# A change to a kernel

A Trainium2 kernel in raw Bass. Each change is traced through the code before it is run; then its result is given, and at the end why.

## The inputs

From the reference program:

~~~python
kernel_name = 'mk_adj_seq_d4_adj_r2_502f45'
~~~

The reference program's inputs, by name, type and shape:

~~~text
x: float32 [32, 256, 256]
adj: float32 [32, 256, 256]
L0_gnn_Wq: float32 [256, 256]
L0_gnn_bq: float32 [256]
L0_gnn_Wk: float32 [256, 256]
L0_gnn_bk: float32 [256]
L0_gnn_Wv: float32 [256, 256]
L0_gnn_bv: float32 [256]
L0_gnn_Wo: float32 [256, 256]
L0_gnn_bo: float32 [256]
L0_gnn_gamma: float32 [256]
L0_gnn_beta: float32 [256]
L1_gnn_W_q: float32 [256, 256]
L1_gnn_b_q: float32 [256]
L1_gnn_W_k: float32 [256, 256]
L1_gnn_b_k: float32 [256]
L1_gnn_W_v: float32 [256, 256]
L1_gnn_b_v: float32 [256]
L1_gnn_w_g: float32 [512]
L1_gnn_b_g: float32 []
L2_gnn_W_fc: float32 [256, 256]
L2_gnn_b_fc: float32 [256]
L2_gnn_w_q: float32 [256, 1]
L2_gnn_b_q: float32 [1]
L2_gnn_w_k: float32 [256, 1]
L2_gnn_b_k: float32 [1]
L3_gnn_Wq: float32 [256, 256]
L3_gnn_bq: float32 [256]
L3_gnn_Wk: float32 [256, 256]
L3_gnn_bk: float32 [256]
L3_gnn_Wv: float32 [256, 256]
L3_gnn_bv: float32 [256]
L3_gnn_Wo: float32 [256, 256]
L3_gnn_bo: float32 [256]
L3_gnn_gamma: float32 [256]
L3_gnn_beta: float32 [256]
~~~

## The kernel

This version passes the check below. Parts that the changes do not touch are left out, as marked.

~~~python
from contextlib import ExitStack
import concourse.bass as bass
from concourse import mybir
F32 = mybir.dt.float32
F32R = mybir.dt.float32r
BF16 = mybir.dt.bfloat16
ALU = mybir.AluOpType
ACT = mybir.ActivationFunctionType
AX_X = mybir.AxisListType.X
P = 128
LAYERS = 4
MHA_LAYERS = (0, 1, 3)
LN_LAYERS = (0, 3)
WT_LAYERS = (1, 3)
GAT = 2
GROUP = 8
RING = 6
NQK = 4
NVF = 4
NFP = 5
NLG = 4
LN_EPS = 1e-5
LOG_EPS = 1e-9
ADJ_MIN = 1e-8
MASKED = -1e30
KEPT = 1e38
NEG_BIG = -1e9
SLOPE = 0.01
K_LO, K_HI, Q_HI, Q_LO = range(4)
WEIGHTS = ("q0", "k0", "v0", "q1", "k1", "v1", "fc", "q3", "k3", "v3")
WIDER = ("v1", "fc")
PE, ACTE, DVE, POOL, SP = "pe", "act", "dve", "pool", "sp"
MHA_PLAN0 = {
    "T": {PE: [-0.473], ACTE: [-0.446], DVE: [-0.471]},
    "Q": {PE: [0.225], ACTE: [0.226], DVE: [0.227]},
    "P": {PE: [1.069], ACTE: [1.165], DVE: [1.986]},
    "V": {PE: [2.402], ACTE: [2.931], DVE: [2.849]},
# ... lines 38 to 47 left out
    "PC": {POOL: [4.559]},
}
MHA_PLAN1 = {
    "T": {PE: [-0.473], ACTE: [-0.446], DVE: [-0.471]},
    "Q": {PE: [0.225], ACTE: [0.226], DVE: [0.227]},
    "P": {PE: [1.069], ACTE: [1.165], DVE: [1.986]},
    "V": {PE: [2.402], ACTE: [2.931], DVE: [2.849]},
# ... lines 55 to 91 left out
    "Y": {DVE: [23.009], ACTE: [24.118], POOL: [23.516]},
}
FIRST_PLAN = {
    "LX": {SP: [-6.376]},
    "LR": {SP: [-4.102]},
    "PR": {POOL: [-3.153]},
}
LAST_PLAN = {
    "OUT": {SP: [24]},
}
GAT_PLAN = {
# ... lines 103 to 113 left out
PITCH = {0: (4, 4), 1: (4, 4), 2: (4.5, 4.5), 3: (4, 4)}
GAT_START, LAST_START = 15, 23
class Item:
    def __init__(self, group, layer, slot):
        self.group, self.l, self.slot = group, layer, slot
        self.batch = group * GROUP + slot
        self.mha, self.ln = layer in MHA_LAYERS, layer in LN_LAYERS
    def place(self, k, start, ahead):
        self.k, self.start = k, start
        self.mi = sum(i.mha for i in ahead)
        self.li = sum(i.ln for i in ahead)
        self.gi = sum(i.l == GAT for i in ahead)
        self.i0 = sum(i.l == 0 for i in ahead)
        self.i1 = sum(i.l == 1 for i in ahead)
        self.wi = sum(i.l in WT_LAYERS for i in ahead)
        self.ar = sum(i.l in (0, GAT) for i in ahead)
def all_items(batches):
    keyed = []
    for group in range(batches // GROUP):
        for layer, at in enumerate((0, GROUP, GAT_START, LAST_START)):
            for slot in range(GROUP):
                keyed.append((group, at + slot, layer, Item(group, layer, slot)))
    items = [x[-1] for x in sorted(keyed, key=lambda x: x[:3])]
    start = 0.0
    for k, i in enumerate(items):
        i.place(k, start, items[:k])
        start += PITCH[i.l][i.slot % 2]
    return items
# ... lines 142 to 151 left out
            at.append((-0.05 if n < 3 else 1.55 + (n - 3), 0, n, engine, "I", items[0]))
    at.sort(key=lambda x: x[:5])
    return {engine: [(stage, i, c) for _, _, c, e, stage, i in at if e == engine] for engine in (PE, ACTE, DVE, POOL, SP)}
GX_STAGES = {"T": "x", "Q": "q", "P": "k", "V": "v", "M": "m", "K": "kb", "W": "pt", "C": "av"}
def gnn_stack(nc, x, adj, adj_t, w, out):
    B, N, D = x.shape
    H, DH = 8, D // 8
    T = N // P
    C = D // P
    G = P // DH
    SCALE = 1.0 / float(DH) ** 0.5
    CH = C * T
    assert N == 2 * P and D == 2 * P
    items = all_items(B)
    order = schedule(items)
    mha = [i for i in items if i.mha]
    gats = [i for i in items if i.l == GAT]
    items_l0 = [i for i in items if i.l == 0]
    items_l1 = [i for i in items if i.l == 1]
    at = {(i.group, i.l, i.slot): i for i in items}
    gx_use, gx_list, sc_use, sc_list, ring_use, ring_list = {}, [], {}, [], {}, []
    pe_place = {(stage, i.k, c): n for n, (stage, i, c) in enumerate(order[PE])}
    def plan_gx(what, i):
        gx_use[what, i.k] = len(gx_list)
        gx_list.append((what, i))
    for stage, i, c in order[PE]:
        if stage == "V" and i.l == 1:
            plan_gx("va", i)
            plan_gx("vb", i)
        elif stage in GX_STAGES:
            plan_gx(GX_STAGES[stage], i)
            if stage == "P" and i.l == 1:
                plan_gx("ca", i)
        elif stage == "F":
            plan_gx("f", i)
        elif stage == "G":
            plan_gx(f"fp{c}", i)
        if stage in ("S", "E"):
            sc_use[stage, i.k, c] = len(sc_list)
            sc_list.append((stage, i, c))
        if stage == "E":
            for t in range(T):
                ring_use[i.k, T * c + t] = len(ring_list)
                ring_list.append((i, T * c + t))
    def in_order(one, other):
        assert pe_place[one] < pe_place[other], (one, other)
    for i in items:
        if i.k >= 2:
            j = items[i.k - 2]
            in_order(("V", j.k, 0) if j.mha else ("G", j.k, T - 1), ("T", i.k, 0))
    for n, i in enumerate(mha):
        if n >= NQK:
            in_order(("E", mha[n - NQK].k, C - 1), ("Q", i.k, 0))
        if n >= NVF:
# ... lines 206 to 211 left out
        j, d = ring_list[n]
        in_order(("A", j.k, d), ("E", i.k, c // T))
    for n, i in enumerate(items_l1[2:]):
        in_order(("S", items_l1[n].k, C - 1), ("P", i.k, 0))
    for n, i in enumerate(gats):
        if n >= NFP:
            in_order(("C", gats[n - NFP].k, 0), ("G", i.k, 0))
# ... lines 219 to 226 left out
    with ExitStack() as ctx:
        def sb(name, shape, dt=F32):
            return ctx.enter_context(nc.sbuf_tensor(name, shape, dt))
        def sem(name):
            return ctx.enter_context(nc.semaphore(name))
        def sbs(name, n, shape, dt=F32):
            return [sb(f"{name}{j}", shape, dt) for j in range(n)]
        def sems(name, n):
            return [sem(f"{name}{j}") for j in range(n)]
        gx = [ctx.enter_context(nc.psum_tensor(f"gx{j}", [P, 512], F32)) for j in range(2)]
        od = [ctx.enter_context(nc.psum_tensor(f"od{j}", [P, 512], F32)) for j in range(C)]
        sc = ctx.enter_context(nc.psum_tensor("sc", [P, G, T * N], F32))
        w_hi = {n: sb(f"wh_{n}", [P, C, D + 2 * (n in WIDER)], F32R) for n in WEIGHTS}
        w_lo = {n: sb(f"wl_{n}", [P, C, D + 2 * (n in WIDER)], F32R) for n in WEIGHTS}
        w_o = {l: sb(f"wo{l}", [P, C, D]) for l in LN_LAYERS}
        cr_hi, cr_lo = sb("cr_hi", [P, C, P], F32R), sb("cr_lo", [P, C, P], F32R)
        b_col = {n: sb(f"bc_{n}", [P, C]) for n in ("q0", "k0", "q1", "k1", "q3", "k3")}
        ln_row = {n: sb(f"lr_{n}", [P, D]) for n in ("g0", "g3", "e0", "e3")}
        fc_row = sb("fc_row", [P, D + 2])
        b_qk2 = sb("b_qk2", [P, 2])
        bg_row = sb("bg_row", [P, 2])
        eps_col = sb("eps_col", [P, 1])
        log_eps_col = sb("log_eps_col", [P, 1])
        row_sel = sb("row_sel", [P, 1])
        b_out = {l: sb(f"bo{l}", [P, D]) for l in MHA_LAYERS}
        ident_r = sb("ident_r", [P, P], F32R)
        ident = ident_r[:].bitcast(F32)
        ident_b = sb("ident_b", [P, P], BF16)
        ones_r = sb("ones_r", [P, P], F32R)
        ones = ones_r[:].bitcast(F32)
        pick = sb("pick", [P, C, P], F32R)
        xs = sb("xs", [P, GROUP, T, D])
        xt_hi = sbs("xt_hi", 2, [P, C, N], F32R)
        xt_lo = sbs("xt_lo", 2, [P, C, N], F32R)
        qk = sbs("qk", NQK, [P, 4, C, N], F32R)
        vf = sbs("vf", NVF, [P, T, D + 2])
# ... lines 263 to 266 left out
        negm = sbs("negm", 2, [P, C, T, G])
        negp = sbs("negp", 2, [P, T, P], F32R)
        m_rows = sbs("m_rows", 2, [P, N], F32R)
        c_rows = sbs("c_rows", 2, [P, N], F32R)
        gate_a = sbs("gate_a", 2, [P, T])
        rden = sbs("rden", C, [P, N])
        rden8 = sbs("rden8", C, [P, N // DH])
# ... lines 274 to 296 left out
        w_plain, w_first = sem("w_plain"), sem("w_first")
        w_hi_set, w_lo_set = sem("w_hi_set"), sem("w_lo_set")
        consts_set, cols_set, pick_set = sem("consts_set"), sem("cols_set"), sem("pick_set")
        rows_set, fc_set, cw_set = sem("rows_set"), sem("fc_set"), sem("cw_set")
        rep_set, folded, b_out_set, xb_set = sem("rep_set"), sem("folded"), sem("b_out_set"), sem("xb_set")
        gx_full = sems("gx_full", 2)
        s_full, e_full, av_done = sem("s_full"), sem("e_full"), sem("av_done")
        x_loaded, stored = sems("x_loaded", GROUP), sems("stored", GROUP)
        adjr_loaded, adjc_loaded = sems("adjr_loaded", 3), sems("adjc_loaded", 3)
        xt_hi_set, xt_lo_set = sem("xt_hi_set"), sem("xt_lo_set")
        qk_hi_set, qk_lo_set = sem("qk_hi_set"), sem("qk_lo_set")
        c_hi_set, c_lo_set, gate_set = sem("c_hi_set"), sem("c_lo_set"), sem("gate_set")
        v_set, set_aside, maxed, shifted, negp_set = sem("v_set"), sem("set_aside"), sem("maxed"), sem("shifted"), sem("negp_set")
        neg_hi_set, m_set, ident_set = sem("neg_hi_set"), sem("m_set"), sem("ident_set")
        exped, weighted = sem("exped"), sem("weighted")
# ... lines 312 to 319 left out
        def gx_of(what, i):
            return gx[gx_use[what, i.k] % 2]
        def gx_sem(what, i):
            return gx_full[gx_use[what, i.k] % 2]
        def gx_count(what, i):
            return gx_use[what, i.k] // 2 + 1
        def v_count(i):
            return i.mi + i.i1 + 1 + (i.l == 1)
        def gx_emptied(what, i):
            old, j = gx_list[gx_use[what, i.k] - 2]
            return {"x": (xt_lo_set, j.k + 1), "q": (qk_lo_set, 4 * j.mi + 2), "k": (qk_lo_set, 4 * j.mi + 4),
                    "ca": (c_lo_set, j.i1 + 1), "v": (v_set, v_count(j)), "va": (v_set, v_count(j) - 1), "vb": (v_set, v_count(j)), "m": (m_set, j.mi + 1),
                    "f": (f_set, j.mi + 1), "fp0": (fp_set, 2 * j.gi + 1), "fp1": (fp_set, 2 * j.gi + 2),
                    "kb": (lg_set, j.gi + 1), "pt": (p2t_set, j.gi + 1), "av": (x_gat_set, j.gi + 1)}[old]
        def sc_emptied(stage, i, c):
            old, j, d = sc_list[sc_use[stage, i.k, c] - 1]
            if old == "S":
                return (maxed, CH * j.mi + T * d + 1), (set_aside, C * j.mi + d + 1)
            return (exped, CH * j.mi + T * d + T),
        def x_ready(i):
            if i.l == 0:
                return x_loaded[i.slot], 16 * (i.group + 1)
            j = at[i.group, i.l - 1, i.slot]
            return (x_ln_set, j.li + 1) if j.ln else (f_set, j.mi + 1) if j.mha else (x_gat_set, j.gi + 1)
        def ring_slot(i, c):
            return ring_use[i.k, c] % RING
        def terms(hi_a, lo_a, hi_b, lo_b):
            return ((hi_a, hi_b), (hi_a, lo_b), (lo_a, hi_b))
        x_all = x.rearrange("b (t p) d -> b p t d", p=P)
        adj_all = adj.rearrange("b (t p) j -> b p t j", p=P)
        adj_t_all = adj_t.rearrange("b (t p) i -> b p t i", p=P)
        out_all = out.rearrange("b (t p) d -> b p t d", p=P)
        first_plain = [(b_col["q0"][:], w["bq0"]), (b_col["k0"][:], w["bk0"])]
# ... lines 353 to 360 left out
        plain += [(b_qk2[:, j:j + 1], w[n].to_broadcast([P, 1])) for j, n in enumerate(("bq2", "bk2"))]
        plain += [(bg_row[:], w["bg"].rearrange("k o -> o k").to_broadcast([P, 2]))]
        FC_STEPS = 2 * (C + 1) + 1
        CONSTS = 8
        ROW_STEPS = 11
        PICK_STEPS = 1 + 3 * G
        CW_STEPS = 2 * C
        block = ctx.enter_context(nc.Block())
        @block.sync
        def _(sp):
            def load_weight(n):
                name = WEIGHTS[n]
                sp.dma_start(staged[name][:, :, 0:D], w[name].rearrange("(c p) e -> p c e", p=P))\
                    .then_inc(w_raw[n], 16)
                if name == "v1":
                    sp.dma_start(staged[name][:, :, D:D + 2], w["g1"].rearrange("p (c k) -> p c k", c=C)).then_inc(w_raw[n], 16)
            rows_of = [a for a in items if a.l in (0, GAT)]
            for s, i, c in order[SP]:
                if s == "LX":
                    if i.k == GROUP - 1:
                        sp.wait_ge(w_lo_set, len(WEIGHTS))
                    if i.group:
                        sp.wait_ge(stored[i.slot], 16 * i.group)
                    sp.dma_start(xs[:, i.slot], x_all[i.batch]).then_inc(x_loaded[i.slot], 16)
                    if i.k == 0:
                        for dst, src in first_plain:
                            sp.dma_start(dst, src).then_inc(w_first, 16)
                        for n in range(3):
                            load_weight(n)
                elif s == "LR":
                    if i.ar >= 3:
                        j = rows_of[i.ar - 3]
                        if j.l == 0:
                            sp.wait_ge(mask_r_set, j.i0 + 1)
                        else:
                            sp.wait_ge(lg_set, j.gi + 1)
                    sp.dma_start(adj_r[i.ar % 3][:], adj_all[i.batch]).then_inc(adjr_loaded[i.ar % 3], 16)
                    if i.k == 0:
                        for dst, src in plain:
                            sp.dma_start(dst, src).then_inc(w_plain, 16)
                        for n in range(3, len(WEIGHTS)):
                            load_weight(n)
                elif s == "LC":
                    if i.mi >= 3:
                        j = mha[i.mi - 3]
                        if j.l == 0:
                            sp.wait_ge(masked_p, CH * j.i0 + CH)
                        else:
                            sp.wait_ge(weighted, CH * j.wi + CH)
                    sp.dma_start(adj_c[i.mi % 3][:], adj_t_all[i.batch]).then_inc(adjc_loaded[i.mi % 3], 16)
                elif s == "OUT":
                    sp.wait_ge(x_ln_set, i.li + 1)
                    sp.dma_start(out_all[i.batch], xs[:, i.slot]).then_inc(stored[i.slot], 16)
            for slot in range(GROUP):
                sp.wait_ge(stored[slot], 16 * (B // GROUP))
        @block.gpsimd
        def _(pool):
            pool.memset(eye0, 0.0).then_inc(consts_set, 1)
            pool.memset(ones, 1.0).then_inc(consts_set, 1)
            pool.memset(eps_col[:], LN_EPS).then_inc(consts_set, 1)
            pool.memset(log_eps_col[:], LOG_EPS).then_inc(consts_set, 1)
            pool.wait_ge(consts_set, 4)
            pool.affine_select(out=eye0, in_=eye0, compare_op=ALU.not_equal, fill=1.0, base=0,
                               pattern=[[-1, P]], channel_multiplier=1).then_inc(consts_set, 1)
            pool.wait_ge(consts_set, 5)
            pool.tensor_copy(ident_b[:], eye0).then_inc(consts_set, 1)
            for n in range(2):
                pool.memset(negp[n][:].bitcast(F32), 0.0).then_inc(consts_set, 1)
            pool.memset(cr_hi[:].bitcast(F32), 0.0).then_inc(rows_set, 1)
            pool.memset(cr_lo[:].bitcast(F32), 0.0).then_inc(rows_set, 1)
            pool.memset(row_sel[:], 0.0).then_inc(rows_set, 1)
            for g in range(G):
                pool.wait_ge(rows_set, 3 + g)
                pool.memset(row_sel[DH * g:DH * g + 2], -1.0).then_inc(rows_set, 1)
            pool.wait_ge(rows_set, 3 + G)
            for g in range(G):
                if g:
                    pool.wait_ge(rows_set, 3 + G + g)
                pool.memset(row_sel[DH * g:DH * g + 1], 0.0).then_inc(rows_set, 1)
            pool.wait_ge(rows_set, ROW_STEPS)
            flat_pick = pick[:].bitcast(F32)
            pool.memset(flat_pick, 0.0).then_inc(pick_set, 1)
            n = 1
            for rows, h, value in ((2, 0, 1.0), (4, 1, 1.0), (2, 1, 0.0)):
                for g in range(G):
                    pool.wait_ge(pick_set, n)
                    pool.memset(flat_pick[DH * g:DH * g + rows, h, :], value).then_inc(pick_set, 1)
                    n += 1
            pool.wait_ge(pick_set, PICK_STEPS)
# ... lines 450 to 454 left out
            def diagonal(buf):
                return buf[:].rearrange("p t (s n) -> p (t s) n", s=T)[:, 0:2 * T:T + 1, :]
            pool.wait_ge(ident_set, 1)
            eye = ident.unsqueeze(1).to_broadcast([P, T, P])
            for s, i, c in order[POOL]:
                if s == "PR":
# ... lines 461 to 469 left out
                    else:
                        pool.tensor_scalar(buf[:], buf[:], 1.0, -NEG_BIG, ALU.subtract, ALU.mult).then_inc(nb_set, 1)
                elif s == "XB":
                    if i.k == 0:
                        pool.wait_ge(b_out_set, 1)
                        pool.wait_ge(w_plain, 16 * len(plain))
                    pool.wait_ge(xt_lo_set, i.k + 1)
                    pool.tensor_tensor(xs[:, i.slot], xs[:, i.slot], b_out[i.l][:].unsqueeze(1).to_broadcast([P, T, D]), ALU.add)\
                        .then_inc(xb_set, 1)
                elif s == "PC":
                    buf = adj_c[i.mi % 3]
                    pool.wait_ge(adjc_loaded[i.mi % 3], 16 * (i.mi // 3 + 1))
                    if i.l == 0:
                        pool.tensor_tensor(diagonal(buf), diagonal(buf), eye, ALU.add).then_inc(eyed_c, 1)
                        pool.wait_ge(eyed_c, i.i0 + 1)
                        pool.tensor_scalar(buf[:], buf[:], 0.0, KEPT, ALU.is_gt, ALU.mult).then_inc(wt_set, 1)
                    elif i.l == 1:
# ... lines 487 to 505 left out
        def _(pe):
            def project(dst, stat, mov, first=True):
                for c in range(C):
                    for n, (st, mv_) in enumerate(terms(stat[0], stat[1], mov[0], mov[1])):
                        mm = pe.matmul(dst, st(c), mv_(c), start=(first and c == 0 and n == 0), stop=(c == C - 1 and n == 2))
                return mm
            def fold_biases():
                pe.wait_ge(w_plain, 16 * len(plain))
                pe.wait_ge(rep_set, C)
                for n, l in enumerate(LN_LAYERS):
                    dst = od[0][:, n * D:(n + 1) * D]
                    pe.matmul(dst, ones[0:1, :], bo_row[l], start=True, stop=False)
                    for h in range(C):
                        mm = pe.matmul(dst, bv_rep[l][:, h, :], w_o[l][:, h, :], start=False, stop=(h == C - 1))
                mm.then_inc(folded, 1)
            pe.wait_ge(consts_set, CONSTS)
            pe.wait_ge(ident_set, 1)
            for s, i, c in order[PE]:
# ... lines 524 to 534 left out
                elif s in "QP":
# ... lines 536 to 541 left out
                    if gx_use[what, i.k] >= 2:
                        pe.wait_ge(*gx_emptied(what, i))
                    wh, wl = w_hi[name], w_lo[name]
                    for m in range(C):
                        mm = project(gx_of(what, i)[:, m * N:(m + 1) * N],
                                     [lambda h, m=m: wh[:, h, m * P:(m + 1) * P],
                                      lambda h, m=m: wl[:, h, m * P:(m + 1) * P]],
                                     [lambda h: xh[:, h, :], lambda h: xl[:, h, :]])
                    mm.then_inc(gx_sem(what, i), 1)
                    if s == "P" and i.l == 1:
                        if newcomer:
                            pe.wait_ge(cw_set, CW_STEPS)
                        pe.wait_ge(*gx_emptied("ca", i))
                        project(gx_of("ca", i)[:, 0:N], [lambda h: cr_hi[:, h, :], lambda h: cr_lo[:, h, :]],
                                [lambda h: xh[:, h, :], lambda h: xl[:, h, :]]).then_inc(gx_sem("ca", i), 1)
                elif s == "V":
                    name = f"v{i.l}"
                    if newcomer:
                        pe.wait_ge(w_lo_set, WEIGHTS.index(name) + 1)
                    wh, wl = w_hi[name], w_lo[name]
                    if i.l != 1:
                        pe.wait_ge(*gx_emptied("v", i))
                    for t in range(T):
                        what = "v" if i.l != 1 else "vb" if t else "va"
# ... lines 566 to 576 left out
                elif s in "SE":
                    if i.k == 0 and s == "S" and c == 0:
                        fold_biases()
                    if c == 0:
                        if s == "S":
                            pe.wait_ge(qk_lo_set, 4 * i.mi + 4)
                            if i.l == 0:
                                pe.wait_ge(mask_r_set, i.i0 + 1)
                            if i.l == 1:
                                pe.wait_ge(c_lo_set, i.i1 + 1)
                        else:
                            pe.wait_ge(m_set, i.mi + 1)
                    if sc_use[s, i.k, c]:
                        for emptied in sc_emptied(s, i, c):
# ... lines 591 to 605 left out
                    for t in range(T):
# ... lines 607 to 612 left out
                        if extra is not None:
                            for g in range(G):
                                rows = slice(DH * g, DH * g + depth)
                                mm = pe.matmul(sc[:, g, t * N:(t + 1) * N], spread[rows, :], extra[rows, :],
                                               start=False, stop=True, skip_group_check=masked)
                    mm.then_inc(s_full if s == "S" else e_full, 1)
                elif s == "M":
                    pe.wait_ge(negp_set, i.mi + 1)
                    pe.wait_ge(*gx_emptied("m", i))
                    for n in range(T):
                        mm = pe.matmul(gx_of("m", i)[:, n * P:(n + 1) * P], negp[i.mi % 2][:, n, :], ident_r[:],
                                       start=True, stop=True)
                    mm.then_inc(gx_sem("m", i), 1)
                elif s == "A":
                    t, grp = c % T, c // T
# ... lines 628 to 674 left out
                    mm.then_inc(gx_sem("kb", i), 1)
# ... lines 676 to 683 left out
                    mm.then_inc(gx_sem("pt", i), 1)
# ... lines 685 to 693 left out
                    mm.then_inc(gx_sem("av", i), 1)
        @block.scalar
        def _(act):
            def split(n):
                name = WEIGHTS[n]
                act.wait_ge(w_raw[n], 32 if name == "v1" else 16)
                if name == "fc":
                    act.wait_ge(fc_set, FC_STEPS)
                act.activation(w_hi[name][:], staged[name][:, :, 0:D + 2 * (name in WIDER)], ACT.Copy,
                               scale=SCALE if name[0] == "q" else 1.0).then_inc(w_hi_set, 1)
            split(0)
            for s, i, c in order[ACTE]:
                newcomer = i.group == 0 and i.slot == 0
                if s == "I":
                    split(c)
                elif s == "T":
                    act.wait_ge(gx_sem("x", i), gx_count("x", i))
                    act.activation(xt_hi[i.k % 2][:].rearrange("p c n -> p (c n)"), gx_of("x", i)[:], ACT.Copy)\
                        .then_inc(xt_hi_set, 1)
                elif s in "QP" and i.mha:
                    what, slot = ("q", Q_HI) if s == "Q" else ("k", K_HI)
                    if newcomer:
                        act.wait_ge(cols_set, 1 if i.l == 0 else 3)
                        act.wait_ge(w_first, 32)
                    act.wait_ge(gx_sem(what, i), gx_count(what, i))
                    for h in range(C):
                        act.activation(qk[i.mi % NQK][:, slot, h, :], gx_of(what, i)[:, h * N:(h + 1) * N], ACT.Identity,
                                       bias=b_col[f"{what}{i.l}"][:, h:h + 1]).then_inc(qk_hi_set, 1)
                    if s == "P" and i.l == 1:
                        act.wait_ge(gx_sem("ca", i), gx_count("ca", i))
                        act.activation(c_rows[i.i1 % 2][:], gx_of("ca", i)[:, 0:N], ACT.Copy).then_inc(c_hi_set, 1)
                elif s == "V" and i.l == 1:
                    for t, what in enumerate(("va", "vb")):
                        act.wait_ge(gx_sem(what, i), gx_count(what, i))
                        act.activation(vf[i.mi % NVF][:, t, :], gx_of(what, i)[:, 0:D + 2], ACT.Copy).then_inc(v_set, 1)
                elif s == "V":
                    act.wait_ge(gx_sem("v", i), gx_count("v", i))
                    act.activation(vf[i.mi % NVF][:, :, 0:D], gx_of("v", i)[:].rearrange("p (t d) -> p t d", t=T), ACT.Copy)\
                        .then_inc(v_set, 1)
                elif s == "S":
                    act.wait_ge(s_full, C * i.mi + c + 1)
                    if i.mi or c:
                        act.wait_ge(maxed, CH * i.mi + T * c)
                    act.activation(aside[:], sc[:, 0:2, :], ACT.Copy).then_inc(set_aside, 1)
                elif s == "M":
                    act.wait_ge(gx_sem("m", i), gx_count("m", i))
                    act.activation(m_rows[i.mi % 2][:], gx_of("m", i)[:, 0:N], ACT.Copy)\
                        .then_inc(m_set, 1)
                elif s == "E":
                    if i.k == 0 and c == 0:
                        act.wait_ge(b_out_set, 1)
                        act.wait_ge(w_lo_set, len(WEIGHTS))
                    act.wait_ge(e_full, C * i.mi + c + 1)
                    for t in range(T):
# ... lines 748 to 775 left out
                    act.wait_ge(gx_sem("pt", i), gx_count("pt", i))
                    act.activation(buf[:, 512:1024], gx_of("pt", i)[:], ACT.Copy).then_inc(p2t_set, 1)
        @block.vector
        def _(dve):
            def split(n):
                name = WEIGHTS[n]
                dve.wait_ge(w_hi_set, n + 1)
                dve.scalar_tensor_tensor(out=w_lo[name][:], in0=staged[name][:, :, 0:D + 2 * (name in WIDER)],
                                         scalar=SCALE if name[0] == "q" else 1.0, in1=w_hi[name][:].bitcast(F32),
                                         op0=ALU.mult, op1=ALU.subtract).then_inc(w_lo_set, 1)
            def extend_fc():
                dve.wait_ge(w_raw[WEIGHTS.index("fc")], 16)
                ext = staged["fc"]
                n = 0
                for j in range(2):
                    for h in range(C):
                        dve.tensor_tensor_reduce(junk, ext[:, h, 0:D], w_qk2[:, j, :], 1.0, 0.0, ALU.mult, ALU.add,
                                                 ext[:, h, D + j:D + j + 1]).then_inc(fc_set, 1)
                        n += 1
                        dve.wait_ge(fc_set, n)
                    dve.tensor_tensor_reduce(junk, fc_row[:, 0:D], w_qk2[:, j, :], 1.0, 0.0, ALU.mult, ALU.add,
                                             fc_row[:, D + j:D + j + 1]).then_inc(fc_set, 1)
                    n += 1
                    dve.wait_ge(fc_set, n)
                dve.tensor_tensor(fc_row[:, D:D + 2], fc_row[:, D:D + 2], b_qk2[:], ALU.add).then_inc(fc_set, 1)
            def spread_rows():
                for dst, src in ((cr_hi, w_hi["v1"]), (cr_lo, w_lo["v1"])):
                    for h in range(C):
                        dve.tensor_copy(dst[:, h, :].rearrange("p (g r) -> p g r", g=G)[:, :, 0:2],
                                        src[:, h, D + 1:D + 2].bitcast(F32).unsqueeze(1).to_broadcast([P, G, 2])).then_inc(cw_set, 1)
            split(0)
            dve.wait_ge(consts_set, CONSTS)
            dve.wait_ge(rows_set, ROW_STEPS)
            dve.tensor_copy(ident_r[:], eye0).then_inc(ident_set, 1)
            for s, i, c in order[DVE]:
                if s == "I":
                    if c == 3:
                        dve.wait_ge(w_plain, 16 * len(plain))
                        for l in LN_LAYERS:
                            dve.tensor_copy(bv_rep[l], bv_col[l].unsqueeze(2).to_broadcast([P, C, P])).then_inc(rep_set, 1)
                    if c == WEIGHTS.index("fc"):
                        extend_fc()
                    split(c)
                    if c == WEIGHTS.index("v1"):
                        dve.wait_ge(w_lo_set, c + 1)
                        spread_rows()
                elif s == "T":
                    dve.wait_ge(xt_hi_set, i.k + 1)
                    dve.tensor_tensor(xt_lo[i.k % 2][:].rearrange("p c n -> p (c n)"), gx_of("x", i)[:],
                                      xt_hi[i.k % 2][:].bitcast(F32).rearrange("p c n -> p (c n)"), ALU.subtract)\
                        .then_inc(xt_lo_set, 1)
                elif s in "QP" and i.mha:
                    what, hi, lo = ("q", Q_HI, Q_LO) if s == "Q" else ("k", K_HI, K_LO)
                    for h in range(C):
                        if h == 0:
                            dve.wait_ge(qk_hi_set, 4 * i.mi + (2 if s == "Q" else 4))
                        dve.scalar_tensor_tensor(out=qk[i.mi % NQK][:, lo, h, :], in0=gx_of(what, i)[:, h * N:(h + 1) * N],
                                                 scalar=b_col[f"{what}{i.l}"][:, h:h + 1],
                                                 in1=qk[i.mi % NQK][:, hi, h, :].bitcast(F32),
                                                 op0=ALU.add, op1=ALU.subtract).then_inc(qk_lo_set, 1)
                    if s == "P" and i.l == 1:
                        dve.wait_ge(c_hi_set, i.i1 + 1)
                        rows = c_rows[i.i1 % 2]
                        dve.scalar_tensor_tensor(out=rows[:], in0=rows[:].bitcast(F32), scalar=row_sel[:],
                                                 in1=gx_of("ca", i)[:, 0:N], op0=ALU.mult, op1=ALU.add).then_inc(c_lo_set, 1)
                elif s == "S":
                    if i.k == 0 and c == 0:
                        dve.wait_ge(folded, 1)
# ... lines 844 to 848 left out
                    dve.tensor_reduce(neg[:, 2:4], sc[:, 2:4, :].rearrange("p g (t n) -> p g t n", t=T), AX_X, ALU.max,
                                      negate=True).then_inc(maxed, 1)
                    dve.wait_ge(set_aside, C * i.mi + c + 1)
                    dve.tensor_reduce(neg[:, 0:2], aside[:].rearrange("p g (t n) -> p g t n", t=T), AX_X, ALU.max,
                                      negate=True).then_inc(maxed, 1)
                elif s == "U":
                    neg = negm[i.mi % 2]
                    pad = negp[i.mi % 2][:].rearrange("p t (g c r) -> p c t g r", g=G, r=2)[:, 0:C]
                    dve.wait_ge(maxed, CH * i.mi + CH)
                    if i.l == 1:
                        a = gate_a[i.i1 % 2]
                        dve.wait_ge(v_set, v_count(i))
                        dve.tensor_scalar(a[:], vf[i.mi % NVF][:, :, D], bg_row[:, 0:1], None, ALU.add).then_inc(gate_set, 1)
                        dve.wait_ge(gate_set, i.i1 + 1)
                        for t in range(T):
                            dve.tensor_scalar(neg[:, :, t, :], neg[:, :, t, :], a[:, t:t + 1], a[:, t:t + 1], ALU.subtract, ALU.add)\
# ... lines 865 to 916 left out
                    dve.wait_ge(gx_sem("kb", i), gx_count("kb", i))
                    for t in range(T):
                        sums = dve.scalar_tensor_tensor(out=buf[:, t * N:(t + 1) * N], in0=gx_of("kb", i)[:, 0:N],
                                                      scalar=fp[i.gi % NFP][:, t, D:D + 1], in1=nb[:, t, :],
                                                      op0=ALU.add, op1=ALU.add)
# ... lines 922 to 934 left out
                    dve.wait_ge(gx_sem("av", i), gx_count("av", i))
                    for t in range(T):
                        xg = dve.scalar_tensor_tensor(out=xs[:, i.slot, t, :], in0=gx_of("av", i)[:, t * D:(t + 1) * D],
                                                      scalar=r2[i.gi % 2][:, t:t + 1], in1=xs[:, i.slot, t, :],
                                                      op0=ALU.mult, op1=ALU.add)
                    xg.then_inc(x_gat_set, 1)
def kernel(**inputs):
# ... lines 942 to 944 left out
    f = {k: np.asarray(v) for k, v in inputs.items()}
    def col(v):
        return np.ascontiguousarray(v.reshape(-1, P).T)
    arrays = {"x": f["x"], "adj": f["adj"], "adj_t": np.ascontiguousarray(f["adj"].transpose(0, 2, 1))}
    for l, prefix in ((0, "L0_gnn_W"), (3, "L3_gnn_W")):
        for m in "qkvo":
            arrays[f"w_{m}{l}"] = np.ascontiguousarray(f[prefix + m].T)
# ... lines 952 to 969 left out
    ap = {k: nc.dram_tensor(f"in_{k}", v.shape, mybir.dt.from_np(v.dtype), kind="ExternalInput").ap()
          for k, v in arrays.items()}
    out = nc.dram_tensor("out", f["x"].shape, F32, kind="ExternalOutput").ap()
    gnn_stack(nc, ap["x"], ap["adj"], ap["adj_t"], {k[2:]: v for k, v in ap.items() if k[:2] == "w_"}, out)
    r = run_bass_kernel_spmd(nc, [{f"in_{k}": v for k, v in arrays.items()}], core_ids=[0])
    return r.results[0]["out"]
~~~

## The check

Each version is built for the chip and then run in the instruction-level simulator with its race detector on. The run must end, and the outputs must be finite and agree with the reference within bounds. A version can fail by a data race, a semaphore race, a deadlock, NaN or inf, wrong values, a read of memory that it has not written, or a refusal by the build. The simulator fills memory that was never written with NaN and refuses most reads of bytes that still belong to an earlier tile. The race detector takes semaphore waits and drains, with what follows from them, as order. Queue order serves between TensorE's matmuls and transposes, except in the row-tile case below; on another engine it does not order a compute instruction's write after an earlier compute instruction's read, whatever the distance. It also counts as data races, when nothing orders them, two engines on one PSUM bank and 32-partition quadrant, reads included; two matmuls from different row tiles of one tiling mode into one bank and quadrant; and two Pool instructions in which different Q7 cores both read or both write the same 16 partitions, the cores being counted from each operand's start partition. A wait on an engine's compute instruction covers its earlier compute instructions. Most reads of SBUF or PSUM bytes last written under another tensor's name are refused, padding included.

## Change 1, to the kernel above

~~~diff
--- before.py
+++ after.py
@@ -31,7 +31,7 @@
 WIDER = ("v1", "fc")
 PE, ACTE, DVE, POOL, SP = "pe", "act", "dve", "pool", "sp"
 MHA_PLAN0 = {
-    "T": {PE: [-0.473], ACTE: [-0.446], DVE: [-0.471]},
+    "T": {ACTE: [-0.446], DVE: [-0.471]},
     "Q": {PE: [0.225], ACTE: [0.226], DVE: [0.227]},
     "P": {PE: [1.069], ACTE: [1.165], DVE: [1.986]},
     "V": {PE: [2.402], ACTE: [2.931], DVE: [2.849]},
@@ -48,6 +48,7 @@
     "PC": {POOL: [4.559]},
 }
 MHA_PLAN1 = {
+    "O": {PE: [3.6], ACTE: [3.61], DVE: [3.2]},
     "T": {PE: [-0.473], ACTE: [-0.446], DVE: [-0.471]},
     "Q": {PE: [0.225], ACTE: [0.226], DVE: [0.227]},
     "P": {PE: [1.069], ACTE: [1.165], DVE: [1.986]},
@@ -92,6 +93,7 @@
     "Y": {DVE: [23.009], ACTE: [24.118], POOL: [23.516]},
 }
 FIRST_PLAN = {
+    "LT": {SP: [-6.6]},
     "LX": {SP: [-6.376]},
     "LR": {SP: [-4.102]},
     "PR": {POOL: [-3.153]},
@@ -152,8 +154,8 @@
             at.append((-0.05 if n < 3 else 1.55 + (n - 3), 0, n, engine, "I", items[0]))
     at.sort(key=lambda x: x[:5])
     return {engine: [(stage, i, c) for _, _, c, e, stage, i in at if e == engine] for engine in (PE, ACTE, DVE, POOL, SP)}
-GX_STAGES = {"T": "x", "Q": "q", "P": "k", "V": "v", "M": "m", "K": "kb", "W": "pt", "C": "av"}
-def gnn_stack(nc, x, adj, adj_t, w, out):
+GX_STAGES = {"O": "ca", "T": "x", "Q": "q", "P": "k", "V": "v", "M": "m", "K": "kb", "W": "pt", "C": "av"}
+def gnn_stack(nc, x, x_t, adj, adj_t, w, out):
     B, N, D = x.shape
     H, DH = 8, D // 8
     T = N // P
@@ -180,8 +182,6 @@
             plan_gx("vb", i)
         elif stage in GX_STAGES:
             plan_gx(GX_STAGES[stage], i)
-            if stage == "P" and i.l == 1:
-                plan_gx("ca", i)
         elif stage == "F":
             plan_gx("f", i)
         elif stage == "G":
@@ -196,9 +196,12 @@
     def in_order(one, other):
         assert pe_place[one] < pe_place[other], (one, other)
     for i in items:
-        if i.k >= 2:
+        if i.k >= 2 and i.l:
             j = items[i.k - 2]
             in_order(("V", j.k, 0) if j.mha else ("G", j.k, T - 1), ("T", i.k, 0))
+        if i.mha:
+            in_order(("Q", i.k, 0), ("V", i.k, 0))
+            in_order(("P", i.k, 0), ("V", i.k, 0))
     for n, i in enumerate(mha):
         if n >= NQK:
             in_order(("E", mha[n - NQK].k, C - 1), ("Q", i.k, 0))
@@ -212,7 +215,7 @@
         j, d = ring_list[n]
         in_order(("A", j.k, d), ("E", i.k, c // T))
     for n, i in enumerate(items_l1[2:]):
-        in_order(("S", items_l1[n].k, C - 1), ("P", i.k, 0))
+        in_order(("S", items_l1[n].k, C - 1), ("O", i.k, 0))
     for n, i in enumerate(gats):
         if n >= NFP:
             in_order(("C", gats[n - NFP].k, 0), ("G", i.k, 0))
@@ -239,7 +242,6 @@
         w_hi = {n: sb(f"wh_{n}", [P, C, D + 2 * (n in WIDER)], F32R) for n in WEIGHTS}
         w_lo = {n: sb(f"wl_{n}", [P, C, D + 2 * (n in WIDER)], F32R) for n in WEIGHTS}
         w_o = {l: sb(f"wo{l}", [P, C, D]) for l in LN_LAYERS}
-        cr_hi, cr_lo = sb("cr_hi", [P, C, P], F32R), sb("cr_lo", [P, C, P], F32R)
         b_col = {n: sb(f"bc_{n}", [P, C]) for n in ("q0", "k0", "q1", "k1", "q3", "k3")}
         ln_row = {n: sb(f"lr_{n}", [P, D]) for n in ("g0", "g3", "e0", "e3")}
         fc_row = sb("fc_row", [P, D + 2])
@@ -247,7 +249,6 @@
         bg_row = sb("bg_row", [P, 2])
         eps_col = sb("eps_col", [P, 1])
         log_eps_col = sb("log_eps_col", [P, 1])
-        row_sel = sb("row_sel", [P, 1])
         b_out = {l: sb(f"bo{l}", [P, D]) for l in MHA_LAYERS}
         ident_r = sb("ident_r", [P, P], F32R)
         ident = ident_r[:].bitcast(F32)
@@ -256,6 +257,7 @@
         ones = ones_r[:].bitcast(F32)
         pick = sb("pick", [P, C, P], F32R)
         xs = sb("xs", [P, GROUP, T, D])
+        x_raw = sbs("x_raw", 2, [P, C, N])
         xt_hi = sbs("xt_hi", 2, [P, C, N], F32R)
         xt_lo = sbs("xt_lo", 2, [P, C, N], F32R)
         qk = sbs("qk", NQK, [P, 4, C, N], F32R)
@@ -267,6 +269,7 @@
         negm = sbs("negm", 2, [P, C, T, G])
         negp = sbs("negp", 2, [P, T, P], F32R)
         m_rows = sbs("m_rows", 2, [P, N], F32R)
+        c_pad = sbs("c_pad", 2, [P, T, P], F32R)
         c_rows = sbs("c_rows", 2, [P, N], F32R)
         gate_a = sbs("gate_a", 2, [P, T])
         rden = sbs("rden", C, [P, N])
@@ -297,15 +300,15 @@
         w_plain, w_first = sem("w_plain"), sem("w_first")
         w_hi_set, w_lo_set = sem("w_hi_set"), sem("w_lo_set")
         consts_set, cols_set, pick_set = sem("consts_set"), sem("cols_set"), sem("pick_set")
-        rows_set, fc_set, cw_set = sem("rows_set"), sem("fc_set"), sem("cw_set")
+        fc_set = sem("fc_set")
         rep_set, folded, b_out_set, xb_set = sem("rep_set"), sem("folded"), sem("b_out_set"), sem("xb_set")
         gx_full = sems("gx_full", 2)
         s_full, e_full, av_done = sem("s_full"), sem("e_full"), sem("av_done")
-        x_loaded, stored = sems("x_loaded", GROUP), sems("stored", GROUP)
+        x_loaded, stored, xt_loaded = sems("x_loaded", GROUP), sems("stored", GROUP), sems("xt_loaded", 2)
         adjr_loaded, adjc_loaded = sems("adjr_loaded", 3), sems("adjc_loaded", 3)
         xt_hi_set, xt_lo_set = sem("xt_hi_set"), sem("xt_lo_set")
         qk_hi_set, qk_lo_set = sem("qk_hi_set"), sem("qk_lo_set")
-        c_hi_set, c_lo_set, gate_set = sem("c_hi_set"), sem("c_lo_set"), sem("gate_set")
+        c_hi_set, c_pad_set, c_set, gate_set = sem("c_hi_set"), sem("c_pad_set"), sem("c_set"), sem("gate_set")
         v_set, set_aside, maxed, shifted, negp_set = sem("v_set"), sem("set_aside"), sem("maxed"), sem("shifted"), sem("negp_set")
         neg_hi_set, m_set, ident_set = sem("neg_hi_set"), sem("m_set"), sem("ident_set")
         exped, weighted = sem("exped"), sem("weighted")
@@ -328,7 +331,7 @@
         def gx_emptied(what, i):
             old, j = gx_list[gx_use[what, i.k] - 2]
             return {"x": (xt_lo_set, j.k + 1), "q": (qk_lo_set, 4 * j.mi + 2), "k": (qk_lo_set, 4 * j.mi + 4),
-                    "ca": (c_lo_set, j.i1 + 1), "v": (v_set, v_count(j)), "va": (v_set, v_count(j) - 1), "vb": (v_set, v_count(j)), "m": (m_set, j.mi + 1),
+                    "ca": (c_set, j.i1 + 1), "v": (v_set, v_count(j)), "va": (v_set, v_count(j) - 1), "vb": (v_set, v_count(j)), "m": (m_set, j.mi + 1),
                     "f": (f_set, j.mi + 1), "fp0": (fp_set, 2 * j.gi + 1), "fp1": (fp_set, 2 * j.gi + 2),
                     "kb": (lg_set, j.gi + 1), "pt": (p2t_set, j.gi + 1), "av": (x_gat_set, j.gi + 1)}[old]
         def sc_emptied(stage, i, c):
@@ -346,6 +349,7 @@
         def terms(hi_a, lo_a, hi_b, lo_b):
             return ((hi_a, hi_b), (hi_a, lo_b), (lo_a, hi_b))
         x_all = x.rearrange("b (t p) d -> b p t d", p=P)
+        x_t_all = x_t.rearrange("b (c p) n -> b p c n", p=P)
         adj_all = adj.rearrange("b (t p) j -> b p t j", p=P)
         adj_t_all = adj_t.rearrange("b (t p) i -> b p t i", p=P)
         out_all = out.rearrange("b (t p) d -> b p t d", p=P)
@@ -361,10 +365,8 @@
         plain += [(b_qk2[:, j:j + 1], w[n].to_broadcast([P, 1])) for j, n in enumerate(("bq2", "bk2"))]
         plain += [(bg_row[:], w["bg"].rearrange("k o -> o k").to_broadcast([P, 2]))]
         FC_STEPS = 2 * (C + 1) + 1
-        CONSTS = 8
-        ROW_STEPS = 11
+        CONSTS = 10
         PICK_STEPS = 1 + 3 * G
-        CW_STEPS = 2 * C
         block = ctx.enter_context(nc.Block())
         @block.sync
         def _(sp):
@@ -376,7 +378,12 @@
                     sp.dma_start(staged[name][:, :, D:D + 2], w["g1"].rearrange("p (c k) -> p c k", c=C)).then_inc(w_raw[n], 16)
             rows_of = [a for a in items if a.l in (0, GAT)]
             for s, i, c in order[SP]:
-                if s == "LX":
+                if s == "LT":
+                    if i.i0 >= 2:
+                        sp.wait_ge(xt_lo_set, items_l0[i.i0 - 2].k + 1)
+                    for j in items_l0[0:2] if i.i0 == 0 else items_l0[i.i0:i.i0 + (i.i0 > 1)]:
+                        sp.dma_start(x_raw[j.i0 % 2][:], x_t_all[j.batch]).then_inc(xt_loaded[j.i0 % 2], 16)
+                elif s == "LX":
                     if i.k == GROUP - 1:
                         sp.wait_ge(w_lo_set, len(WEIGHTS))
                     if i.group:
@@ -426,18 +433,7 @@
             pool.tensor_copy(ident_b[:], eye0).then_inc(consts_set, 1)
             for n in range(2):
                 pool.memset(negp[n][:].bitcast(F32), 0.0).then_inc(consts_set, 1)
-            pool.memset(cr_hi[:].bitcast(F32), 0.0).then_inc(rows_set, 1)
-            pool.memset(cr_lo[:].bitcast(F32), 0.0).then_inc(rows_set, 1)
-            pool.memset(row_sel[:], 0.0).then_inc(rows_set, 1)
-            for g in range(G):
-                pool.wait_ge(rows_set, 3 + g)
-                pool.memset(row_sel[DH * g:DH * g + 2], -1.0).then_inc(rows_set, 1)
-            pool.wait_ge(rows_set, 3 + G)
-            for g in range(G):
-                if g:
-                    pool.wait_ge(rows_set, 3 + G + g)
-                pool.memset(row_sel[DH * g:DH * g + 1], 0.0).then_inc(rows_set, 1)
-            pool.wait_ge(rows_set, ROW_STEPS)
+                pool.memset(c_pad[n][:].bitcast(F32), 0.0).then_inc(consts_set, 1)
             flat_pick = pick[:].bitcast(F32)
             pool.memset(flat_pick, 0.0).then_inc(pick_set, 1)
             n = 1
@@ -473,7 +469,10 @@
                     if i.k == 0:
                         pool.wait_ge(b_out_set, 1)
                         pool.wait_ge(w_plain, 16 * len(plain))
-                    pool.wait_ge(xt_lo_set, i.k + 1)
+                    if i.l == 0:
+                        pool.wait_ge(*x_ready(i))
+                    else:
+                        pool.wait_ge(xt_lo_set, i.k + 1)
                     pool.tensor_tensor(xs[:, i.slot], xs[:, i.slot], b_out[i.l][:].unsqueeze(1).to_broadcast([P, T, D]), ALU.add)\
                         .then_inc(xb_set, 1)
                 elif s == "PC":
@@ -548,12 +547,6 @@
                                       lambda h, m=m: wl[:, h, m * P:(m + 1) * P]],
                                      [lambda h: xh[:, h, :], lambda h: xl[:, h, :]])
                     mm.then_inc(gx_sem(what, i), 1)
-                    if s == "P" and i.l == 1:
-                        if newcomer:
-                            pe.wait_ge(cw_set, CW_STEPS)
-                        pe.wait_ge(*gx_emptied("ca", i))
-                        project(gx_of("ca", i)[:, 0:N], [lambda h: cr_hi[:, h, :], lambda h: cr_lo[:, h, :]],
-                                [lambda h: xh[:, h, :], lambda h: xl[:, h, :]]).then_inc(gx_sem("ca", i), 1)
                 elif s == "V":
                     name = f"v{i.l}"
                     if newcomer:
@@ -583,7 +576,7 @@
                             if i.l == 0:
                                 pe.wait_ge(mask_r_set, i.i0 + 1)
                             if i.l == 1:
-                                pe.wait_ge(c_lo_set, i.i1 + 1)
+                                pe.wait_ge(c_set, i.i1 + 1)
                         else:
                             pe.wait_ge(m_set, i.mi + 1)
                     if sc_use[s, i.k, c]:
@@ -616,6 +609,12 @@
                                 mm = pe.matmul(sc[:, g, t * N:(t + 1) * N], spread[rows, :], extra[rows, :],
                                                start=False, stop=True, skip_group_check=masked)
                     mm.then_inc(s_full if s == "S" else e_full, 1)
+                elif s == "O":
+                    pe.wait_ge(c_pad_set, i.i1 + 1)
+                    pe.wait_ge(*gx_emptied("ca", i))
+                    for n in range(T):
+                        mm = pe.matmul(gx_of("ca", i)[:, n * P:(n + 1) * P], c_pad[i.i1 % 2][:, n, :], ident_r[:], start=True, stop=True)
+                    mm.then_inc(gx_sem("ca", i), 1)
                 elif s == "M":
                     pe.wait_ge(negp_set, i.mi + 1)
                     pe.wait_ge(*gx_emptied("m", i))
@@ -707,9 +706,17 @@
                 if s == "I":
                     split(c)
                 elif s == "T":
-                    act.wait_ge(gx_sem("x", i), gx_count("x", i))
-                    act.activation(xt_hi[i.k % 2][:].rearrange("p c n -> p (c n)"), gx_of("x", i)[:], ACT.Copy)\
-                        .then_inc(xt_hi_set, 1)
+                    hi = xt_hi[i.k % 2][:].rearrange("p c n -> p (c n)")
+                    if i.l == 0:
+                        act.wait_ge(xt_loaded[i.i0 % 2], 16 * (i.i0 // 2 + 1))
+                        if i.k >= 2:
+                            j = items[i.k - 2]
+                            what = "fp1" if j.l == GAT else "vb" if j.l == 1 else "v"
+                            act.wait_ge(gx_sem(what, j), gx_count(what, j))
+                        act.activation(hi, x_raw[i.i0 % 2][:].rearrange("p c n -> p (c n)"), ACT.Copy).then_inc(xt_hi_set, 1)
+                    else:
+                        act.wait_ge(gx_sem("x", i), gx_count("x", i))
+                        act.activation(hi, gx_of("x", i)[:], ACT.Copy).then_inc(xt_hi_set, 1)
                 elif s in "QP" and i.mha:
                     what, slot = ("q", Q_HI) if s == "Q" else ("k", K_HI)
                     if newcomer:
@@ -719,9 +726,6 @@
                     for h in range(C):
                         act.activation(qk[i.mi % NQK][:, slot, h, :], gx_of(what, i)[:, h * N:(h + 1) * N], ACT.Identity,
                                        bias=b_col[f"{what}{i.l}"][:, h:h + 1]).then_inc(qk_hi_set, 1)
-                    if s == "P" and i.l == 1:
-                        act.wait_ge(gx_sem("ca", i), gx_count("ca", i))
-                        act.activation(c_rows[i.i1 % 2][:], gx_of("ca", i)[:, 0:N], ACT.Copy).then_inc(c_hi_set, 1)
                 elif s == "V" and i.l == 1:
                     for t, what in enumerate(("va", "vb")):
                         act.wait_ge(gx_sem(what, i), gx_count(what, i))
@@ -735,6 +739,9 @@
                     if i.mi or c:
                         act.wait_ge(maxed, CH * i.mi + T * c)
                     act.activation(aside[:], sc[:, 0:2, :], ACT.Copy).then_inc(set_aside, 1)
+                elif s == "O":
+                    act.wait_ge(gx_sem("ca", i), gx_count("ca", i))
+                    act.activation(c_rows[i.i1 % 2][:], gx_of("ca", i)[:, 0:N], ACT.Copy).then_inc(c_set, 1)
                 elif s == "M":
                     act.wait_ge(gx_sem("m", i), gx_count("m", i))
                     act.activation(m_rows[i.mi % 2][:], gx_of("m", i)[:, 0:N], ACT.Copy)\
@@ -798,14 +805,8 @@
                     n += 1
                     dve.wait_ge(fc_set, n)
                 dve.tensor_tensor(fc_row[:, D:D + 2], fc_row[:, D:D + 2], b_qk2[:], ALU.add).then_inc(fc_set, 1)
-            def spread_rows():
-                for dst, src in ((cr_hi, w_hi["v1"]), (cr_lo, w_lo["v1"])):
-                    for h in range(C):
-                        dve.tensor_copy(dst[:, h, :].rearrange("p (g r) -> p g r", g=G)[:, :, 0:2],
-                                        src[:, h, D + 1:D + 2].bitcast(F32).unsqueeze(1).to_broadcast([P, G, 2])).then_inc(cw_set, 1)
             split(0)
             dve.wait_ge(consts_set, CONSTS)
-            dve.wait_ge(rows_set, ROW_STEPS)
             dve.tensor_copy(ident_r[:], eye0).then_inc(ident_set, 1)
             for s, i, c in order[DVE]:
                 if s == "I":
@@ -816,12 +817,10 @@
                     if c == WEIGHTS.index("fc"):
                         extend_fc()
                     split(c)
-                    if c == WEIGHTS.index("v1"):
-                        dve.wait_ge(w_lo_set, c + 1)
-                        spread_rows()
                 elif s == "T":
                     dve.wait_ge(xt_hi_set, i.k + 1)
-                    dve.tensor_tensor(xt_lo[i.k % 2][:].rearrange("p c n -> p (c n)"), gx_of("x", i)[:],
+                    turned_x = x_raw[i.i0 % 2][:].rearrange("p c n -> p (c n)") if i.l == 0 else gx_of("x", i)[:]
+                    dve.tensor_tensor(xt_lo[i.k % 2][:].rearrange("p c n -> p (c n)"), turned_x,
                                       xt_hi[i.k % 2][:].bitcast(F32).rearrange("p c n -> p (c n)"), ALU.subtract)\
                         .then_inc(xt_lo_set, 1)
                 elif s in "QP" and i.mha:
@@ -833,11 +832,6 @@
                                                  scalar=b_col[f"{what}{i.l}"][:, h:h + 1],
                                                  in1=qk[i.mi % NQK][:, hi, h, :].bitcast(F32),
                                                  op0=ALU.add, op1=ALU.subtract).then_inc(qk_lo_set, 1)
-                    if s == "P" and i.l == 1:
-                        dve.wait_ge(c_hi_set, i.i1 + 1)
-                        rows = c_rows[i.i1 % 2]
-                        dve.scalar_tensor_tensor(out=rows[:], in0=rows[:].bitcast(F32), scalar=row_sel[:],
-                                                 in1=gx_of("ca", i)[:, 0:N], op0=ALU.mult, op1=ALU.add).then_inc(c_lo_set, 1)
                 elif s == "S":
                     if i.k == 0 and c == 0:
                         dve.wait_ge(folded, 1)
@@ -851,6 +845,15 @@
                     dve.wait_ge(set_aside, C * i.mi + c + 1)
                     dve.tensor_reduce(neg[:, 0:2], aside[:].rearrange("p g (t n) -> p g t n", t=T), AX_X, ALU.max,
                                       negate=True).then_inc(maxed, 1)
+                elif s == "O":
+                    gate_c = vf[i.mi % NVF][:, :, D + 1:D + 2].to_broadcast([P, T, G])
+                    pad = c_pad[i.i1 % 2][:].rearrange("p t (g r) -> p t g r", g=G)
+                    dve.wait_ge(v_set, v_count(i))
+                    if i.i1 >= 2:
+                        dve.wait_ge(c_set, i.i1 - 1)
+                    dve.tensor_copy(pad[:, :, :, 0], gate_c).then_inc(c_hi_set, 1)
+                    dve.wait_ge(c_hi_set, i.i1 + 1)
+                    dve.tensor_tensor(pad[:, :, :, 1], gate_c, pad[:, :, :, 0].bitcast(F32), ALU.subtract).then_inc(c_pad_set, 1)
                 elif s == "U":
                     neg = negm[i.mi % 2]
                     pad = negp[i.mi % 2][:].rearrange("p t (g c r) -> p c t g r", g=G, r=2)[:, 0:C]
@@ -945,7 +948,7 @@
     f = {k: np.asarray(v) for k, v in inputs.items()}
     def col(v):
         return np.ascontiguousarray(v.reshape(-1, P).T)
-    arrays = {"x": f["x"], "adj": f["adj"], "adj_t": np.ascontiguousarray(f["adj"].transpose(0, 2, 1))}
+    arrays = {"x": f["x"], "x_t": np.ascontiguousarray(f["x"].transpose(0, 2, 1)), "adj": f["adj"], "adj_t": np.ascontiguousarray(f["adj"].transpose(0, 2, 1))}
     for l, prefix in ((0, "L0_gnn_W"), (3, "L3_gnn_W")):
         for m in "qkvo":
             arrays[f"w_{m}{l}"] = np.ascontiguousarray(f[prefix + m].T)
@@ -970,6 +973,6 @@
     ap = {k: nc.dram_tensor(f"in_{k}", v.shape, mybir.dt.from_np(v.dtype), kind="ExternalInput").ap()
           for k, v in arrays.items()}
     out = nc.dram_tensor("out", f["x"].shape, F32, kind="ExternalOutput").ap()
-    gnn_stack(nc, ap["x"], ap["adj"], ap["adj_t"], {k[2:]: v for k, v in ap.items() if k[:2] == "w_"}, out)
+    gnn_stack(nc, ap["x"], ap["x_t"], ap["adj"], ap["adj_t"], {k[2:]: v for k, v in ap.items() if k[:2] == "w_"}, out)
     r = run_bass_kernel_spmd(nc, [{f"in_{k}": v for k, v in arrays.items()}], core_ids=[0])
     return r.results[0]["out"]
~~~

### Trace

1. The diff, hunk by hunk.
 - Plans: `MHA_PLAN0` drops PE from "T". `MHA_PLAN1` gains stage "O" (PE 3.6, ACT 3.61, DVE 3.2). `FIRST_PLAN` gains "LT" on SP at -6.6.
 - Planning: `GX_STAGES` gains "O": "ca", and the "ca" use planned with "P" goes. The T assertion skips layer 0; Q-before-V and P-before-V are asserted; the S assertion names "O".
 - SBUF: `cr_hi`, `cr_lo` and `row_sel` go. `x_raw` and `c_pad` come, two of each.
 - Semaphores: `rows_set`, `cw_set`, `c_lo_set` go; `xt_loaded`, `c_pad_set`, `c_set` come. `CONSTS` is 10.
 - SP loads transposed x. Pool zeroes `c_pad`, and XB waits for `x_ready` on layer 0.
 - PE: the cr projection is replaced by an "O" transpose. ACT: T has a layer 0 branch, and an "O" copy is added. DVE: T reads `x_raw` on layer 0, "O" fills `c_pad`, and the c_rows fix-up is gone.
 - Host: the array `x_t` is added.

2. Constants. Four memsets, `affine_select` and the `ident_b` copy give 6. The loop `for n in range(2)` now increments twice per trip, giving 10 = `CONSTS`. DVE waits 10 and PE waits 10, so the zeros of `c_pad` precede any DVE write. The removed `rows_set` waits covered the memsets of `cr_*` and `row_sel`, all gone. Pool's own `pool.wait_ge(rows_set, ROW_STEPS)` stood before a memset of `pick`, a different tensor.

3. LT indexing. With i0=0, `items_l0[0:2]` loads items 0 and 1 into x_raw0 and x_raw1. With i0=1 the slice is `[1:1]`, empty. With i0=2 it is `[2:3]`, into x_raw0, after `xt_lo_set >= items_l0[0].k + 1`. The last item loads itself once. Each item is loaded exactly once.
 ACT waits `16 * (i0 // 2 + 1)`: 16 for items 0 and 1, 32 for items 2 and 3. Could two loads share one semaphore in flight? Load 2 waits for DVE T of item 0, which waited on ACT T, which waited for 16. One load per semaphore is therefore in flight. The Trainium skill's DMA page warns that two in-flight DMAs on one semaphore can meet a wait early; that does not arise.

4. WAR on `x_raw`. Its readers are ACT (hi) and DVE (lo). DVE T waits `xt_hi_set >= k+1`, and SP waits for the later `xt_lo_set`. Both reads are covered.

5. SP blocking. LT at start-6.6 needs T of the layer 0 item two before, in nominal time 8 earlier at about -8.47. For group 1, i0=8 needs item 6, long done. LX for group 1 needs `stored`, with OUT nominally at 24 of a start 32 earlier, against 25.4 for LT. The SP order has no backward edge here.

6. WAR on `xt_hi`/`xt_lo` for layer 0. The old path went through PE's T. The new one is `act.wait_ge(gx_sem(what, j), gx_count(what, j))`, j = items[k-2]. For k=2, j is layer 0, "v". For k=0 and 1 there is no earlier reader. At the first item of group 1, j is a layer 3 item, again "v". The two new assertions put Q and P ahead of V on PE, so the wait on V's last matmul covers all three readers. DVE's write of `xt_lo` follows `xt_hi_set`. Layers above 0 keep the T assertion and the gx wait. This holds.

7. XB for layer 0. PE no longer reads `xs` there, so `x_loaded[slot] >= 16*(group+1)` is the needed edge: the add reads landed data. Layer 1 and 3 keep the `xt_lo_set` wait, which follows PE's reads.

8. Layout and values. `"b (c p) n -> b p c n"` places x[n, c*128+p] at [p, c, n], the same as the PE transpose did. ACT rounds it into F32R, and DVE subtracts that from the fp32 source: two SBUF inputs, both starting at partition 0, so the same quadrant. `x_raw` is written by the DMA under its own name first.

9. O on DVE. `gate_c` is column D+1 of `vf`, [P, T, 1] broadcast to [P, T, 4]. Column D+1 holds g1's second column, the one that the old `spread_rows` copied. `v_set >= v_count(i)`: for l=1 both "va" and "vb" are counted, so both halves with D+2 columns are there. The pad view is [P, 2, 4, 32], and `[:, :, :, 0]` is [P, 2, 4]; the shapes match. The second instruction reads what the first wrote, after `c_hi_set >= i1+1`, one increment per item. This closes the same-engine read-after-write that the Trainium skill's Vector page says a DRAIN does not make safe.

10. `c_pad` reuse. At i1=2, DVE waits `c_set >= 1`, which ACT raises after copying the transposes of item 0 out of gx, so PE has read the pad. At the last item the same offset applies.

11. O on PE. Output n fills columns n*128..n*128+127 of the "ca" bank with c_pad[:, n, :] transposed. Row 32g is hi, row 32g+1 is lo, the others zero. Formerly row 32g was the rounded c (row_sel 0) and row 32g+1 was c minus hi (row_sel -1). The same meaning; hi and lo pass exactly through an identity. Both matmuls use start=True, and the Trainium skill's PSUM page says this clears bits, not data, so the first block stays.

12. `c_rows` reuse. ACT writes item i1's rows after the "ca" matmuls; `in_order(("S", items_l1[n].k, C - 1), ("O", i.k, 0))` places the S of i1-2 ahead on PE. S waits `c_set >= i1+1`, raised by ACT, now the only writer and the only reader of the "ca" bank. `gx_emptied` maps "ca" to that same semaphore.

13. gx rotation. The first uses are q(0), k(1), v(2); v's unconditional wait indexes 0, which is valid. In layer 1, va and vb are at 2.402, the next layer 1 T at 3.527, ca at 3.6. ca's bank was vb's, emptied by ACT at 2.931; x's was va's. Chain: ACT V 2.931, DVE O 3.2, PE O 3.6, ACT O 3.61, always forward. Does S on PE come after 3.6, and how do M and F fall between? Those plan lines are left out; the printed ones show no cycle.

14. vf reuse against the new DVE read. `c_pad_set` is waited on by PE's O, and a later V on PE precedes ACT's overwrite by its gx wait. Ordered.

15. Space. Added are 4096 B of `x_raw` and 2048 B of `c_pad`; removed are 2052 B. Growth is about 4 KiB, and the total cannot be formed. Which plan layer 3 takes, and whether unseen lines name "T" of layer 0 or another "O", is left out too.

16. Weighing. No fault was met in the printed lines. The riskiest new access is ACT's write of `xt_hi` on layer 0, closed by the wait on V of items[k-2] together with the Q and P assertions. The remaining doubt is the unseen schedule and the SBUF total. The forecast is a pass.

Verdict before the run: it passes the check (chance of passing: 77 in 100).

### Result

The version passed the check.

## Why change 1 passed

A near version deadlocked:

~~~text
DeadlockException: Deadlock detected!
simulate(): machine quiescent with 55 timeline(s) still parked — deadlock:
  core 0 I-102: parked on SemWait { wait: SyncWait { sync_type: semaphore, id: 185, ant_name: Some("masked_p"), wait_mode: sem_ge_imm, wait_value: Some(4), wait_reg: None }, receive_overhead_ns: 0 }
  core 0 I-2089: parked on SemWait { wait: SyncWait { sync_type: semaphore, id: 152, ant_name: Some("xt_lo_set"), wait_mode: sem_ge_imm, wait_value: Some(1), wait_reg: None }, receive_overhead_ns: 29 }
~~~

From that version to this one:

~~~diff
--- before.py
+++ after.py
@@ -94,4 +94,5 @@
 }
 FIRST_PLAN = {
+    "LT": {SP: [-6.6]},
     "LX": {SP: [-6.376]},
     "LR": {SP: [-4.102]},
~~~

Layer 0's transposed x now comes from a DMA, and only the SP branch `if s == "LT":` issues it. That branch runs only if the schedule holds LT items, and `"LT": {SP: [-6.6]},` in `FIRST_PLAN` puts them there. ACT's T of items 0 and 1 waits `xt_loaded[i.i0 % 2]` for 16, and DVE's T waits `xt_hi_set`, which ACT's copy raises.

The near version lacks that one plan line. Nothing then loads `x_raw` or increments `xt_loaded`, so ACT cannot pass its first T. The message fits: I-2089 is parked on `xt_lo_set` at 1, the increment that DVE's T of item 0 would make. I-102 on `masked_p` at 4 matches SP's `sp.wait_ge(masked_p, CH * j.i0 + CH)` for j.i0 = 0, with CH = C * T = 4: likely further downstream of the same stop. ACT's own wait on `xt_loaded` is not among the two printed of 55, so that link comes from the code.

The deciding rule is in the code: a wait needs an instruction that is really emitted to make its increment, and here emission depends on the plan tables. With LT present, items 0 and 1 load on the first visit, and each later layer 0 item loads once, after `xt_lo_set` of the layer 0 item two before.

On a chip. No chip run of this version is shown, and a pass in the simulator leaves that open.

The trace in hindsight. Step 3 decided it: each layer 0 item is loaded once, and its ACT waits of 16 and 32 recount correctly. It took the LT entry noted in step 1 as given, without saying that the plan line alone makes the loads exist.

Step 13's "The first uses are q(0), k(1), v(2)" agrees with the printed lines: item 0's Q, P and V stand at 0.225, 1.069 and 2.402, and with pitch 4 the next item's Q comes at 4.225. In step 12, "the only writer" holds for `c_rows` but not for the "ca" bank, which PE's matmuls write; the ordering argued there is unaffected. 

Steps 13 and 15 rested on left-out plan lines and an unformed space total. The pass settles both for the build and simulator: the schedule ends, and SBUF suffices.

To carry over. When a load moves into a new stage of a table-driven schedule, check that the plan table holds an entry for that stage on the issuing engine, since without it every wait on the load's semaphore stays unmet.
